# A change to a kernel

A Trainium2 kernel in raw Bass. Each change is traced through the code before it is run; then its result is given, and at the end why.

## The inputs

From the reference program:

~~~python
kernel_name = 'mk_conv_seq_d1_conv_nchw256_70c581'
~~~

The reference program's inputs, by name, type and shape:

~~~text
x: float32 [8, 256, 160, 160]
L0_conv_fusion_w: float32 [256, 1024]
L0_conv_fusion_b: float32 [256]
L0_conv_bn1_g: float32 [256]
L0_conv_bn1_b: float32 [256]
L0_conv_bn1_m: float32 [256]
L0_conv_bn1_v: float32 [256]
L0_conv_sa_w: float32 [1, 2, 7, 7]
L0_conv_ca_w1: float32 [16, 256]
L0_conv_ca_w2: float32 [256, 16]
L0_conv_proj_w: float32 [1024, 256]
L0_conv_proj_b: float32 [1024]
L0_conv_bn2_g: float32 [1024]
L0_conv_bn2_b: float32 [1024]
L0_conv_bn2_m: float32 [1024]
L0_conv_bn2_v: float32 [1024]
~~~

## The kernel

This version passes the check below. Parts that the changes do not touch are left out, as marked.

~~~python
from contextlib import ExitStack
import concourse.bass as bass
from concourse import mybir
F32 = mybir.dt.float32
F32R = mybir.dt.float32r
ALU = mybir.AluOpType
ACT = mybir.ActivationFunctionType
AX = mybir.AxisListType
P = 128
EPS = 1e-5
ROWS = [6, 6, 6, 6, 6, 5, 5] * 2
EXTRA = 7
THIRD = 40
CPX = 800
class Slot:
    def __init__(self, k, tiles, lag, nt):
        self.k = k
        self.a = k < nt
        self.turn = 1 <= k <= nt
        self.c = lag <= k < nt + lag
        self.c_next = lag <= k + 1 < nt + lag
        self.load_next = k + 1 < nt
# ... lines 23 to 25 left out
        self.kc = k - lag
        self.pc = self.kc % 2
        self.kn = self.kc + 1
# ... lines 29 to 31 left out
        self.next_is_first = self.c_next and self.kn % tiles == 0
        self.nb = self.b - 1
        self.phase = self.t if self.b >= 1 and self.t <= lag - tiles and self.nb < nt // tiles else None
def haar_block(nc, x, fusion_w, fusion_b, bn1_g, bn1_b, bn1_m, bn1_v, sa_w, ca_w1, ca_w2,
               proj_w, proj_b, bn2_g, bn2_b, bn2_m, bn2_v, out):
    B, C, H, W = x.shape
    H2, W2 = H // 2, W // 2
    CT = C // P
    TILES = len(ROWS)
    LAG = TILES + EXTRA
    NT = B * TILES
    RMAX = max(ROWS)
    PXM = RMAX * W2
    XPM = 4 * PXM
    NPX = H2 * W2
    RINGPX = 3 * THIRD * W2
    NCH = NPX // CPX
    HID = ca_w1.shape[0]
    OC = proj_w.shape[0]
    NB = OC // P
    KS = sa_w.shape[2]
    PAD = KS // 2
    NK = 2 * KS
    GROUP = 32
    RING = 4
    FIRST = [sum(ROWS[:t]) for t in range(TILES)]
# ... lines 58 to 61 left out
    map_dram = nc.dram_tensor("map_scratch", [2, NPX], F32, kind="Internal").ap()
    sig_dram = nc.dram_tensor("sig_scratch", [1, NPX], F32, kind="Internal").ap()
    def px_of(k):
        return ROWS[k % TILES] * W2
    def ring_px(b, px, n):
        half, rest = divmod(px, THIRD * W2)
        at = (2 * b + half) % 3 * THIRD * W2 + rest
        return slice(at, at + n)
    def ring(k):
        b, t = divmod(k, TILES)
        return ring_px(b, FIRST[t] * W2, px_of(k))
    def dram(v, k, i):
        b, t = divmod(k, TILES)
        return v[b, i, :, 4 * FIRST[t] * W2:4 * (FIRST[t] + ROWS[t]) * W2]
    with ExitStack() as ctx:
        def sb(name, shape, dt=F32):
            return ctx.enter_context(nc.sbuf_tensor(name, shape, dt))
        def sem(name):
            return ctx.enter_context(nc.semaphore(name))
        fused = sb("fused", [P, CT, RINGPX])
# ... lines 82 to 84 left out
        xre = sb("xre", [P, RING, XPM])
# ... lines 86 to 89 left out
        y_hi = sb("y_hi", [P, 2, CT, PXM], F32R)
        y_lo = sb("y_lo", [P, 2, CT, PXM], F32R)
        relu = sb("relu", [P, 2, PXM])
        sd = sb("sd", [P, 2, 2 * PXM])
        sm = sb("sm", [P, PXM])
        sigb = sb("sigb", [P, CPX])
        maps = sb("maps", [H2, 2, W2 + 2 * PAD])
        band = sb("band", [H2, NK, H2])
        sig = sb("sig", [H2, W2])
        ident = sb("ident", [P, P])
        blockmax = sb("blockmax", [P, NPX // GROUP])
        blocksum = sb("blocksum", [P, NPX // GROUP])
# ... lines 102 to 115 left out
        ch = sb("ch", [P, CT])
        across_all = sigb[0:NPX // GROUP // 2, 0:4 * GROUP].rearrange("p (m h j) -> p m h j", m=2, h=2)
        gates = [sigb[:, :], xre[:, RING - 1, 0:CPX]]
        mx = sd[:, 0, 0:PXM]
        turned = sd[:, 1, 0:PXM]
        turned_sum = sd[:, 0, PXM:2 * PXM]
        turned_last = sigb[:, 4 * GROUP:4 * GROUP + PXM]
        eye_pad = relu[0:W2, 0, 0:W2 + 2 * PAD]
        taps = relu[0:W2, 1, 0:NK * KS]
        cell = xin
        y_last = sd[:, 1, 0:PXM]
        last_gate = [v[:, :, :].rearrange("p a b -> p (a b)").bitcast(F32)[:, 0:NPX // 2] for v in (x_lo, x_hi)]
        stage = fused[:, 1, 2 * THIRD * W2:3 * THIRD * W2]
        stage2 = fused[:, 0, 2 * THIRD * W2:3 * THIRD * W2]
# ... lines 130 to 137 left out
        pp = [ctx.enter_context(nc.psum_tensor(f"pp{j}", [P, 512], F32)) for j in range(4)]
        pfs = ctx.enter_context(nc.psum_tensor("pfs", [P, 1024], F32))
        pf = [pfs[:, j * 512:(j + 1) * 512] for j in range(2)]
        pm = ctx.enter_context(nc.psum_tensor("pm", [P, 1024], F32))
# ... lines 142 to 177 left out
        xlo_ready = [sem(f"xlo_ready{i}") for i in range(CT)]
        x_used0 = sem("x_used0")
        f_psum = sem("f_psum")
        f_ready = sem("f_ready")
        mx_ready = sem("mx_ready")
        turned_ready = sem("turned_ready")
        blockmax_ready = sem("blockmax_ready")
        sm_ready = sem("sm_ready")
        sum_turned = sem("sum_turned")
        blocksum_ready = sem("blocksum_ready")
        across_psum = sem("across_psum")
        across_ready = sem("across_ready")
# ... lines 190 to 203 left out
        hi_ready = sem("hi_ready")
        lo_ready = sem("lo_ready")
        y_ready = sem("y_ready")
        lo_pool = sem("lo_pool")
        p_psum = sem("p_psum")
        r_ready = sem("r_ready")
        sd_ready = sem("sd_ready")
        cell_ready = sem("cell_ready")
# ... lines 212 to 215 left out
        LL, LH, HL, HH = range(4)
        GATED = {2: (0, 1), 3: (2, 3), 4: (4, 5), 5: (6, 7)}
        LAST = LAG - TILES
        def other(k):
            return 3 <= k < LAG and k % 2 == 1
        def before(k):
            return max((j for j in range(max(k - 3, 0), k) if other(j) == other(k)), default=-1)
        def bank(k, o):
            return (pp if other(k) else pf)[o]
        def need(eng, s, value):
            if value > 0:
                eng.wait_ge(s, value)
        slots = [Slot(k, TILES, LAG, NT) for k in range(NT + LAG)]
        def pairs(i, k):
            return xin[:, i, 0:4 * px_of(k)].rearrange("p (z w s) -> p s z w", w=W2, s=2)
        def halves(v, i, k):
            return v[:, i, 0:4 * px_of(k)].rearrange("p (s z w) -> p s z w", s=2, w=W2)
        def adding(kc, i):
            return kc + LAG < NT or kc + LAG - NT in GATED
        def plain_upto(g):
            return sum(not adding(*divmod(n, 2)) for n in range(g + 1))
        def span_of(k):
            t = k % TILES
            block = FIRST[t] * W2 // GROUP
            return block, block * GROUP, (FIRST[t] + ROWS[t]) * W2 - block * GROUP
        THREE = 2 * (NT - LAG)
        home = [g % 3 for g in range(THREE)]
        tail_homes = [3] + home[-3:]
        home += [tail_homes[g % 4] for g in range(2 * LAG)]
        def turns(g):
            return sum(home[n] == home[g] for n in range(g))
        def uses(g, by_dma):
            return sum(home[n] == home[g] and adding(*divmod(n, 2)) == by_dma for n in range(g + 1))
        def pooled(kc):
            return kc + LAG - 1 >= NT
        def lowers(kc):
            return sum(1 if pooled(n) else CT for n in range(kc + 1))
        def wait_lower(eng, kc):
            eng.wait_ge(lo_ready, lowers(kc))
            if pooled(kc):
                eng.wait_ge(lo_pool, kc + LAG - NT)
        block = ctx.enter_context(nc.Block())
        @block.sync
        def _(sp):
# ... lines 260 to 265 left out
            for i in range(CT):
                sp.dma_start(xin[:, i, 0:4 * px_of(0)], dram(x_v, 0, i)).then_inc(x_landed[i], 16)
            sp.dma_start(pw, proj_w.rearrange("(t p) c -> p t c", p=P)).then_inc(pw_landed, 16)
            sp.dma_start(m1, ca_w1).then_inc(mlp_landed, 16)
# ... lines 270 to 273 left out
            def load_x(k, i):
                sp.wait_ge(xlo_ready[i], k)
                sp.dma_start(xin[:, i, 0:4 * px_of(k)], dram(x_v, k, i)).then_inc(x_landed[i], 16)
            def load_residual(kc, i):
                g = 2 * kc + i
                if g == 0:
                    sp.wait_ge(wf_psum, 4)
                need(sp, stored[home[g]], 16 * turns(g))
                if g == THREE:
                    sp.wait_ge(mult_done, CT * NCH * (NT // TILES - 1))
                sp.dma_start(xre[:, home[g], 0:4 * px_of(kc)], dram(x_v, kc, i)).then_inc(xre_landed[home[g]], 16)
            def store(kc, i):
                g = 2 * kc + i
                if adding(kc, i):
                    sp.wait_ge(x_added[home[g]], 16 * uses(g, True))
                else:
                    sp.wait_ge(x_summed, plain_upto(g))
                sp.dma_start(dram(out_v, kc, i), xre[:, home[g], 0:4 * px_of(kc)]).then_inc(stored[home[g]], 16)
            def load_sig(s, c):
                if c == 0:
                    sp.wait_ge(sig_stored, 16 * (s.nb + 1))
                need(sp, mult_done, CT * (NCH * s.nb + max(c - 1, 0)))
                sp.dma_start(gates[c % 2], sig_dram[:, c * CPX:(c + 1) * CPX].to_broadcast([P, CPX])
                             ).then_inc(sigb_landed[c % 2], 16)
            def store_sig(s):
                need(sp, mult_done, CT * NCH * s.nb)
                sp.wait_ge(sig_ready, s.nb + 1)
                sp.dma_start(sig_dram.rearrange("o (h w) -> (o h) w", w=W2), sig[:, :]).then_inc(sig_stored, 16)
            def body(s):
                if s.phase in GATED and s.a:
                    if GATED[s.phase][0] == 0:
                        load_sig(s, 0)
                    load_sig(s, GATED[s.phase][1])
                if s.load_second:
                    load_x(s.k + 2, 0)
                if s.c and not s.c_is_first:
                    store(s.kc - 1, 1)
                if s.c_next and not adding(s.kn, 0):
                    load_residual(s.kn, 0)
                if s.phase in GATED and s.a and GATED[s.phase][1] + 1 < NCH:
                    load_sig(s, GATED[s.phase][1] + 1)
                if s.load_second:
                    load_x(s.k + 2, 1)
                if s.phase == 0:
                    sp.wait_ge(across_ready, 2 * (s.nb + 1))
                    for m in range(2):
                        sp.dma_start(map_dram[m:m + 1, :].rearrange("o (h p j) -> (o p) h j", h=2, j=GROUP),
                                     across_all[:, m, :, :]).then_inc(map_stored, 16)
                if s.phase == 1 and s.a:
                    store_sig(s)
                if s.c:
                    store(s.kc, 0)
                if s.c_next and not adding(s.kn, 1):
                    load_residual(s.kn, 1)
                if s.phase == 0:
                    sp.wait_ge(map_stored, 32 * (s.nb + 1))
                    need(sp, conv_psum, s.nb)
                    sp.dma_start(maps[:, :, PAD:PAD + W2], map_dram.rearrange("m (h w) -> h m w", w=W2)
                                 ).then_inc(map_landed, 16)
                if s.phase == 1 and not s.a:
                    store_sig(s)
                    for i in range(CT):
                        sp.wait_ge(xlo_ready[i], NT)
                    sp.wait_ge(f_psum, CT * NT)
                    sp.wait_ge(sig_stored, 16 * (s.nb + 1))
                    for h in range(2):
                        sp.dma_start(last_gate[h], sig_dram[:, h * NPX // 2:(h + 1) * NPX // 2].to_broadcast([P, NPX // 2])
                                     ).then_inc(last_landed[h], 16)
# ... lines 342 to 346 left out
            for p in range(RING):
                sp.wait_ge(stored[p], 16 * home.count(p))
        @block.gpsimd
        def _(gp):
            nc.gpsimd.memset(ident[:, :], 0.0).then_inc(pool_mem, 1)
            nc.gpsimd.memset(eye_pad, 0.0).then_inc(pool_mem, 1)
            nc.gpsimd.memset(maps[:, :, :], 0.0).then_inc(ones_ready, 1)
            gp.wait_ge(pool_mem, 2)
            nc.gpsimd.affine_select(out=ident[:, :], in_=ident[:, :], compare_op=ALU.not_equal, fill=1.0,
                                    base=0, pattern=[[-1, P]], channel_multiplier=1).then_inc(ident_ready, 1)
            nc.gpsimd.affine_select(out=eye_pad, in_=eye_pad, compare_op=ALU.not_equal, fill=1.0,
                                    base=PAD, pattern=[[-1, W2 + 2 * PAD]], channel_multiplier=1
                                    ).then_inc(ident_ready, 1)
            def channel_sum(s):
                k = s.k - 1
                block, px, n = span_of(k)
                here = ring_px(k // TILES, px, n)
                gp.wait_ge(f_ready, CT * (k + 1))
                if s.load_next:
                    gp.wait_ge(xlo_ready[0], s.k + 2)
                need(gp, sum_turned, k)
                nc.gpsimd.tensor_tensor(sm[:, 0:n], fused[:, 0, here], fused[:, 1, here],
                                        ALU.add).then_inc(sm_ready, 1)
            def add_x(kc, i):
                g = 2 * kc + i
                gp.wait_ge(cell_ready, 2 * (g + 1))
                nc.gpsimd.dma_start(xre[:, home[g], 0:4 * px_of(kc)], dram(x_v, kc, i), accum_op=ALU.add
                                    ).then_inc(x_added[home[g]], 16)
            def lower(kc):
                n_px = px_of(kc)
                gp.wait_ge(y_ready, kc + LAG - NT)
                gp.wait_ge(hi_ready, CT * (kc + 1))
                nc.gpsimd.tensor_tensor(y_lo[:, kc % 2, 1, 0:n_px], y_last[:, 0:n_px],
                                        y_hi[:, kc % 2, 1, 0:n_px].bitcast(F32), ALU.subtract).then_inc(lo_pool, 1)
            def sum_x(kc, i):
                g = 2 * kc + i
                gp.wait_ge(xre_landed[home[g]], 16 * uses(g, False))
                gp.wait_ge(cell_ready, 2 * (g + 1))
                for n in range(4):
                    part_of = slice(n * px_of(kc), (n + 1) * px_of(kc))
                    x = xre[:, home[g], part_of]
                    ins = nc.gpsimd.tensor_tensor(x, x, cell[:, g % 2, part_of], ALU.add)
                ins.then_inc(x_summed, 1)
            def body(s):
                if s.phase == LAST and pooled(s.kc):
                    lower(s.kc)
                if s.c and not s.c_is_first:
                    if adding(s.kc - 1, 1):
                        add_x(s.kc - 1, 1)
                    else:
                        sum_x(s.kc - 1, 1)
                if s.turn:
                    channel_sum(s)
                if s.c_next and not s.next_is_first and pooled(s.kn) and not s.a:
                    lower(s.kn)
                if s.c and adding(s.kc, 0):
                    add_x(s.kc, 0)
                elif s.c:
                    sum_x(s.kc, 0)
            for s in slots:
                body(s)
            sum_x(NT - 1, 1)
        @block.tensor
# ... lines 410 to 450 left out
            def excite_channels(s):
                pe.wait_ge(hid_ready, s.nb + 1)
                need(pe, ch_ready, s.nb)
                for i in range(CT):
                    mm = pe.matmul(excited[:, i:i + 1], excite[:, i * P:(i + 1) * P], hid_sum[:, :],
                                   start=True, stop=True)
                mm.then_inc(logit_psum, 1)
# ... lines 458 to 481 left out
            def convolve(s):
                pe.wait_ge(map_landed, 16 * (s.nb + 1))
                pe.wait_ge(band_pass, KS * NK)
                for j in range(NK):
                    mm = pe.matmul(conv, band[:, j, :], maps[:, j // KS, j % KS:j % KS + W2],
                                   start=(j == 0), stop=(j == NK - 1))
                mm.then_inc(conv_psum, 1)
            def body(s):
                if s.a:
                    fusion(s, 0)
                if s.phase == LAST and not s.a:
                    excite_channels(s)
                if s.c_is_first:
                    pe.wait_ge(f_ready, CT * (LAG - 1))
                if s.c and s.phase != LAST:
                    wait_lower(pe, s.kc)
                    project(s, 0)
                if s.a:
                    fusion(s, 1)
                if s.phase == 0:
                    pe.wait_ge(mlp_ready, 2)
                    pe.wait_ge(blockmax_ready, s.k)
                    pe.wait_ge(blocksum_ready, s.k)
                    for to, blocks in ((across_sum, blocksum), (across, blockmax)):
                        for h in range(2):
                            n = NPX // GROUP // 2
                            mm = pe.transpose(to[:, h * P:(h + 1) * P], blocks[:, h * n:(h + 1) * n], ident[:, :])
                    mm.then_inc(across_psum, 1)
                if s.phase == 1 and s.a:
                    convolve(s)
                if s.phase == LAST:
                    wait_lower(pe, s.kc)
                    project(s, 0)
                if s.c:
                    project(s, 1)
                if s.phase == 1 and not s.a:
                    convolve(s)
                if s.phase == LAST - 1:
                    pe.wait_ge(pool_ready, 2 * (s.nb + 1))
                    for i in range(CT):
                        mm = pe.matmul(squeezed, squeeze[:, i, :], pool[:, i, :], start=(i == 0), stop=(i == CT - 1))
                    mm.then_inc(hid_psum, 1)
# ... lines 524 to 528 left out
        def _(act):
            def x_upper(k, i):
                act.wait_ge(x_landed[i], 16 * (k + 1))
                need(act, *((x_used0, k) if i == 0 else (f_psum, CT * k)))
                nc.scalar.activation(halves(x_hi, i, k), pairs(i, k), ACT.Copy).then_inc(xhi_ready[i], 1)
# ... lines 534 to 546 left out
            def prepare_late():
                act.wait_ge(bias_ready, 3)
                for q in range(4):
                    act.wait_ge(wp_psum, q + 1)
                    nc.scalar.activation(wp_hi[:, q // 2, (q % 2) * 512:(q % 2 + 1) * 512], pp[q][:, :],
                                         ACT.Copy).then_inc(wphi_ready, 1)
                act.wait_ge(mlp_psum, 1)
                nc.scalar.activation(squeeze[:, :, :].rearrange("p a b -> p (a b)"), pm[:, 512:512 + CT * HID],
                                     ACT.Copy).then_inc(mlp_ready, 1)
                nc.scalar.activation(excite[:, :], pm[0:HID, 640:640 + C], ACT.Copy).then_inc(mlp_ready, 1)
            def relus(s, i):
                g = 2 * s.kc + i
                n_px = px_of(s.kc)
                for n, j in enumerate((LH, HH)):
                    act.wait_ge(p_psum, 4 * g + 1 + 2 * n)
                    need(act, sd_ready, 4 * g - 2 + 2 * n)
                    nc.scalar.activation(relu[:, n, 0:n_px], pp[j][:, 0:n_px], ACT.Relu,
                                         bias=bias2[:, j * CT + i:j * CT + i + 1]).then_inc(r_ready, 1)
            def chunk_means(s, hand):
                c = GATED[s.phase - 1][hand]
                act.wait_ge(mult_done, CT * (NCH * s.nb + c + 1))
                act.wait_ge(across_ready, 2 * (s.nb + 1))
                need(act, pool_ready, 2 * s.nb)
                for i in range(CT):
                    need(act, csum_done, CT * (NCH * s.nb + c) + i)
                    nc.scalar.activation(junk, fused[:, i, ring_px(s.nb, c * CPX, CPX)],
                                         ACT.Copy, scale=1.0 / NPX,
                                         accum_out=part[:, 0, i, c:c + 1]).then_inc(csum_done, 1)
            def spatial_gate(s):
                act.wait_ge(conv_psum, s.nb + 1)
                need(act, sig_stored, 16 * s.nb)
                nc.scalar.activation(sig[:, :], conv, ACT.Sigmoid).then_inc(sig_ready, 1)
            def upper(kc):
                n_px = px_of(kc)
                need(act, p_psum, 8 * (kc - 1))
                if pooled(kc):
                    need(act, lo_pool, kc + LAG - NT - 1)
                    act.wait_ge(sd_ready, 8 * (NT - LAG))
                    act.wait_ge(cell_ready, 4 * (NT - LAG))
                    act.wait_ge(blockmax_ready, NT)
                    nc.scalar.activation(y_last[:, 0:n_px], fused[:, 1, ring(kc)], ACT.Copy,
                                         scale=ch[:, 1:2]).then_inc(y_ready, 1)
                for i in range(CT):
                    nc.scalar.activation(y_hi[:, kc % 2, i, 0:n_px], fused[:, i, ring(kc)], ACT.Copy,
                                         scale=ch[:, i:i + 1]).then_inc(hi_ready, 1)
            def body(s):
                if s.phase == LAST:
                    act.wait_ge(hid_psum, s.nb + 1)
                    nc.scalar.activation(hid[:, :], squeezed, ACT.Relu, accum_out=hid_sum[:, :]).then_inc(hid_ready, 1)
                if s.phase == LAST:
                    act.wait_ge(logit_psum, s.nb + 1)
                    if s.c and not s.c_is_first:
                        wait_lower(act, s.kc - 1)
                    nc.scalar.activation(ch[:, :], excited, ACT.Sigmoid).then_inc(ch_ready, 1)
                    act.wait_ge(ch_ready, s.nb + 1)
                    upper(s.kc)
                means_due = s.phase is not None and s.phase - 1 in GATED
                if means_due:
                    chunk_means(s, 0)
                if s.load_next:
                    x_upper(s.k + 1, 0)
                if s.c and s.phase != LAST:
                    relus(s, 0)
                if s.c_next and not s.next_is_first and s.phase != LAST:
                    upper(s.kn)
                if means_due:
                    chunk_means(s, 1)
                if s.load_next and other(s.k) != other(s.k + 1):
                    x_upper(s.k + 1, 1)
                if s.a:
                    if s.phase == LAST:
                        wait_lower(act, s.kc)
                    for o in range(CT):
                        act.wait_ge(f_psum, CT * s.k + o + 1)
                        nc.scalar.activation(fused[:, o, ring(s.k)], bank(s.k, o)[:, 0:px_of(s.k)], ACT.Relu,
                                             bias=bias1[:, o:o + 1]).then_inc(f_ready, 1)
                if s.load_next and other(s.k) == other(s.k + 1):
                    x_upper(s.k + 1, 1)
                if s.phase == 1 and s.a:
                    spatial_gate(s)
                if s.phase == LAST:
                    relus(s, 0)
                    upper(s.kn)
                if s.c:
                    relus(s, 1)
                if s.phase == 1 and not s.a:
                    spatial_gate(s)
# ... lines 634 to 638 left out
        def _(dve):
            steps = [0]
            def link(ins):
                steps[0] += 1
                ins.then_inc(dve_step, 1)
                dve.wait_ge(dve_step, steps[0])
            def haar(o):
                w = tmp if o == 0 else tmp2
                for j in range(2):
                    nc.vector.tensor_tensor(w[:, 2 * j, :], fw[:, o, 2 * j, :], fw[:, o, 2 * j + 1, :], ALU.add)
                    ins = nc.vector.tensor_tensor(w[:, 2 * j + 1, :], fw[:, o, 2 * j, :], fw[:, o, 2 * j + 1, :],
                                                  ALU.subtract)
                link(ins)
                for r in range(2):
                    nc.vector.tensor_tensor(fh[:, o, 2 * r, :], w[:, r, :], w[:, 2 + r, :], ALU.add
                                            ).then_inc(fh_ready, 1)
                    nc.vector.tensor_tensor(fh[:, o, 2 * r + 1, :], w[:, r, :], w[:, 2 + r, :], ALU.subtract
                                            ).then_inc(fh_ready, 1)
            def scale_and_bias(v, cols):
                link(nc.vector.tensor_tensor(t1[:, 2, cols], t1[:, 2, cols], v[:, 1, :], ALU.mult))
                link(nc.vector.tensor_tensor(t1[:, 3, cols], v[:, 0, :], v[:, 3, :], ALU.subtract))
                link(nc.vector.tensor_tensor(t1[:, 3, cols], t1[:, 3, cols], t1[:, 2, cols], ALU.mult))
                link(nc.vector.tensor_tensor(t1[:, 3, cols], t1[:, 3, cols], v[:, 2, :], ALU.add))
                ins = nc.vector.tensor_scalar(t1[:, 2, cols], t1[:, 2, cols], 0.5, None, ALU.mult)
                ins.then_inc(scale_ready, 1)
            def x_lower(k, i):
                dve.wait_ge(xhi_ready[i], k + 1)
                nc.vector.tensor_tensor(halves(x_lo, i, k), pairs(i, k), halves(x_hi, i, k).bitcast(F32),
                                        ALU.subtract).then_inc(xlo_ready[i], 1)
# ... lines 668 to 688 left out
            def prepare_late():
                for q in range(4):
                    dve.wait_ge(wphi_ready, q + 1)
                    cols = slice((q % 2) * 512, (q % 2 + 1) * 512)
                    nc.vector.tensor_tensor(wp_lo[:, q // 2, cols], pp[q][:, :], wp_hi[:, q // 2, cols].bitcast(F32),
                                            ALU.subtract).then_inc(wplo_ready, 1)
            x_lower(0, 1)
            scale_and_bias(v2, slice(CT, CT + NB))
# ... lines 697 to 701 left out
            link(nc.vector.tensor_scalar(bias2, bias2, 0.5, None, ALU.mult))
            nc.vector.tensor_scalar(nbias2[:, :], bias2, -1.0, None, ALU.mult).then_inc(bias_ready, 1)
            ll, hl = bias2[:, LL * CT:LL * CT + CT], bias2[:, HL * CT:HL * CT + CT]
            nc.vector.tensor_tensor(both[:, 0, :], ll, hl, ALU.add).then_inc(bias_ready, 1)
            nc.vector.tensor_tensor(both[:, 1, :], ll, hl, ALU.subtract).then_inc(bias_ready, 1)
            dve.wait_ge(bias_ready, 3)
            def bands(dy):
                for j in range(NK):
                    at = (j // KS * KS + dy) * KS + j % KS
                    tap = taps[:, at:at + 1]
                    eye = eye_pad[:, dy:dy + H2]
                    if dy == 0:
                        ins = nc.vector.tensor_scalar(band[:, j, :], eye, tap, None, ALU.mult)
                    else:
                        if j == 0:
                            dve.wait_ge(band_pass, NK * dy)
                        ins = nc.vector.scalar_tensor_tensor(band[:, j, :], eye, tap, band[:, j, :],
                                                             ALU.mult, ALU.add)
                    ins.then_inc(band_pass, 1)
            def butterfly(s, i, n):
                both_rows = slice(0, 2 * px_of(s.kc))
                return pfs[:, both_rows] if n == 1 and not s.a else sd[:, n, both_rows]
            def butterflies(s, i):
                g = 2 * s.kc + i
                n_px = px_of(s.kc)
                if s.a and i == 1:
                    dve.wait_ge(turned_ready, s.k + 1)
                    dve.wait_ge(blockmax_ready, s.k + 1)
                if s.turn and (i == 1 or s.phase == LAST):
                    dve.wait_ge(blocksum_ready, s.k)
                if not s.a:
                    dve.wait_ge(f_ready, CT * NT)
                for n, j in enumerate((LL, HL)):
                    dve.wait_ge(p_psum, 4 * g + 2 + 2 * n)
                    dve.wait_ge(r_ready, 2 * g + 1 + n)
                    rows = butterfly(s, i, n).rearrange("p (y e w) -> p y e w", e=2, w=W2)
                    p = pp[j][:, 0:n_px].rearrange("p (y w) -> p y w", w=W2)
                    q = relu[:, n, 0:n_px].rearrange("p (y w) -> p y w", w=W2)
                    need(dve, cell_ready, 2 * g)
                    low = nbias2[:, j * CT + i:j * CT + i + 1]
                    nc.vector.scalar_tensor_tensor(rows[:, :, 0, :], p, low, q, ALU.max, ALU.add
                                                   ).then_inc(sd_ready, 1)
                    nc.vector.scalar_tensor_tensor(rows[:, :, 1, :], p, low, q, ALU.max, ALU.subtract
                                                   ).then_inc(sd_ready, 1)
            def cells(s, i):
                g = 2 * s.kc + i
                n_px = px_of(s.kc)
                dve.wait_ge(sd_ready, 4 * (g + 1))
                if adding(s.kc, i):
                    need(dve, stored[home[g]], 16 * turns(g))
                    to = xre[:, home[g], 0:4 * n_px]
                else:
                    dve.wait_ge(xlo_ready[CT - 1], NT)
                    need(dve, x_summed, plain_upto(g - 2))
                    to = cell[:, g % 2, 0:4 * n_px]
                px = to.rearrange("p (y w c) -> p y w c", w=W2, c=2)
                s0, s1 = (butterfly(s, i, n).rearrange("p (y w) -> p y w", w=W2) for n in range(2))
                for c, op in enumerate((ALU.add, ALU.subtract)):
                    nc.vector.scalar_tensor_tensor(px[:, :, :, c], s0, both[:, c, i:i + 1], s1, ALU.add, op
                                                   ).then_inc(cell_ready, 1)
            def gate(s, c):
                if s.a:
                    dve.wait_ge(sigb_landed[c % 2], 16 * (NCH // 2 * s.nb + c // 2 + 1))
                    g = gates[c % 2]
                else:
                    h, at = divmod(c, NCH // 2)
                    dve.wait_ge(last_landed[h], 16)
                    g = last_gate[h][:, at * CPX:(at + 1) * CPX]
                if c == 0:
                    need(dve, pool_ready, 2 * s.nb)
                for i in range(CT):
                    f = fused[:, i, ring_px(s.nb, c * CPX, CPX)]
                    nc.vector.tensor_tensor_reduce(f, f, g, 1.0, 0.0, ALU.mult, ALU.max,
                                                   part[:, 1, i, c:c + 1]).then_inc(mult_done, 1)
            def lower(kc):
                n_px = px_of(kc)
                for i in range(1 if pooled(kc) else CT):
                    dve.wait_ge(hi_ready, CT * kc + i + 1)
                    nc.vector.scalar_tensor_tensor(y_lo[:, kc % 2, i, 0:n_px], fused[:, i, ring(kc)],
                                                   ch[:, i:i + 1], y_hi[:, kc % 2, i, 0:n_px].bitcast(F32),
                                                   ALU.mult, ALU.subtract).then_inc(lo_ready, 1)
            def channel_max(s):
                block, px, n = span_of(s.k)
                here = ring_px(s.b, px, n)
                dve.wait_ge(f_ready, CT * (s.k + 1))
                if s.c:
                    dve.wait_ge(cell_ready, 4 * s.kc + 2)
                nc.vector.tensor_tensor(mx[:, 0:n], fused[:, 0, here], fused[:, 1, here], ALU.max
                                        ).then_inc(mx_ready, 1)
            def turn(s):
                block, px, n = span_of(s.k)
                blocks = -(-n // GROUP)
                dve.wait_ge(mx_ready, s.k + 1)
                need(dve, blockmax_ready, s.k)
                nc.vector.transpose(turned[:, 0:blocks * GROUP], mx[:, 0:blocks * GROUP]).then_inc(turned_ready, 1)
                dve.wait_ge(turned_ready, s.k + 1)
                need(dve, across_psum, s.b)
                nc.vector.tensor_reduce(blockmax[:, block:block + blocks],
                                        turned[:, 0:blocks * GROUP].rearrange("p (n c) -> p n c", c=GROUP),
                                        AX.X, ALU.max).then_inc(blockmax_ready, 1)
            def turn_sums(s):
                block, px, n = span_of(s.k - 1)
                blocks = -(-n // GROUP)
                dve.wait_ge(sm_ready, s.k)
                if s.phase == 0:
                    to = turned_last
                    need(dve, mult_done, CT * NCH * s.nb)
                else:
                    to = turned_sum
                    if s.c:
                        need(dve, cell_ready, 4 * s.kc if s.phase == LAST else 4 * s.kc + 2)
                need(dve, blocksum_ready, s.k - 1)
                nc.vector.transpose(to[:, 0:blocks * GROUP], sm[:, 0:blocks * GROUP]).then_inc(sum_turned, 1)
                dve.wait_ge(sum_turned, s.k)
                need(dve, across_psum, (s.k - 1) // TILES)
                nc.vector.tensor_reduce(blocksum[:, block:block + blocks],
                                        to[:, 0:blocks * GROUP].rearrange("p (n c) -> p n c", c=GROUP),
                                        AX.X, ALU.add).then_inc(blocksum_ready, 1)
            def spatial_maps(s):
                dve.wait_ge(across_psum, s.nb + 1)
                need(dve, mult_done, CT * NCH * s.nb)
                for m, (groups, op) in enumerate(((across_sum, ALU.add), (across, ALU.max))):
                    nc.vector.tensor_reduce(across_all[:, m, :, :],
                                            groups.rearrange("p (h a j) -> p h j a", h=2, j=GROUP),
                                            AX.X, op).then_inc(across_ready, 1)
            def pool_chunks(s):
                dve.wait_ge(csum_done, CT * NCH * (s.nb + 1))
                dve.wait_ge(mult_done, CT * NCH * (s.nb + 1))
                nc.vector.tensor_reduce(pool[:, :, 0], part[:, 0, :, :], AX.X, ALU.add).then_inc(pool_ready, 1)
                nc.vector.tensor_reduce(pool[:, :, 1], part[:, 1, :, :], AX.X, ALU.max).then_inc(pool_ready, 1)
            def body(s):
                ahead = s.phase == LAST
                if s.load_next:
                    x_lower(s.k + 1, 0)
                if ahead and not s.a:
                    lower(s.kc)
                elif s.c and not ahead:
                    butterflies(s, 0)
                    if s.phase == 0:
                        turn_sums(s)
                    if s.phase == LAST - 1:
                        pool_chunks(s)
                    cells(s, 0)
                if s.c_next and not s.next_is_first and not ahead:
                    lower(s.kn)
                if s.phase == LAST - 1 and not s.c:
                    pool_chunks(s)
                if s.turn and not (s.phase == 0 and s.c):
                    turn_sums(s)
                if s.phase in GATED:
                    gate(s, GATED[s.phase][0])
                if ahead:
                    butterflies(s, 0)
                    cells(s, 0)
                    if s.c_next:
                        lower(s.kn)
                if s.load_next and other(s.k) != other(s.k + 1):
                    x_lower(s.k + 1, 1)
                if s.a:
                    channel_max(s)
                if s.load_next and other(s.k) == other(s.k + 1):
                    x_lower(s.k + 1, 1)
                if s.a:
                    turn(s)
                if s.phase == 0:
                    spatial_maps(s)
                if s.c_next and s.next_is_first and s.load_next:
                    lower(s.kn)
                if s.c:
                    butterflies(s, 1)
                    cells(s, 1)
                if 1 <= s.k <= KS:
                    bands(s.k - 1)
                if s.phase in GATED:
                    gate(s, GATED[s.phase][1])
            dve.wait_ge(taps_landed, 16)
# ... lines 878 to 885 left out
_INS = ["x"] + ["L0_conv_" + n for n in (
    "fusion_w", "fusion_b", "bn1_g", "bn1_b", "bn1_m", "bn1_v", "sa_w", "ca_w1", "ca_w2",
    "proj_w", "proj_b", "bn2_g", "bn2_b", "bn2_m", "bn2_v")]
def kernel(**inputs):
# ... lines 890 to 895 left out
    for name in _INS:
        a = _np.ascontiguousarray(inputs[name])
        arrays[f"in_{name}_dram"] = a
        args.append(nc.dram_tensor(f"in_{name}_dram", a.shape, _mybir.dt.from_np(a.dtype), kind="ExternalInput").ap())
    shape = inputs["x"].shape
    args.append(nc.dram_tensor("out_0_dram", shape, _mybir.dt.float32, kind="ExternalOutput").ap())
# ... lines 902 to 905 left out
~~~

## The check

Each version is built for the chip and then run in the instruction-level simulator with its race detector on. The run must end, and the outputs must be finite and agree with the reference within bounds. A version can fail by a data race, a semaphore race, a deadlock, NaN or inf, wrong values, a read of memory that it has not written, or a refusal by the build. The simulator fills memory that was never written with NaN and refuses most reads of bytes that still belong to an earlier tile.

## Change 1, to the kernel above

~~~diff
--- before.py
+++ after.py
@@ -91,7 +91,7 @@
         y_lo = sb("y_lo", [P, 2, CT, PXM], F32R)
         relu = sb("relu", [P, 2, PXM])
         sd = sb("sd", [P, 2, 2 * PXM])
-        sm = sb("sm", [P, PXM])
+        y_full = sb("y_full", [P, PXM])
         sigb = sb("sigb", [P, CPX])
         maps = sb("maps", [H2, 2, W2 + 2 * PAD])
         band = sb("band", [H2, NK, H2])
@@ -116,14 +116,12 @@
         ch = sb("ch", [P, CT])
         across_all = sigb[0:NPX // GROUP // 2, 0:4 * GROUP].rearrange("p (m h j) -> p m h j", m=2, h=2)
         gates = [sigb[:, :], xre[:, RING - 1, 0:CPX]]
-        mx = sd[:, 0, 0:PXM]
-        turned = sd[:, 1, 0:PXM]
-        turned_sum = sd[:, 0, PXM:2 * PXM]
-        turned_last = sigb[:, 4 * GROUP:4 * GROUP + PXM]
+        stats = xre[:, RING - 1, 2 * PXM:4 * PXM]
+        turned = sd[:, 0, :]
+        turned_last = xre[:, RING - 1, 0:2 * PXM]
         eye_pad = relu[0:W2, 0, 0:W2 + 2 * PAD]
         taps = relu[0:W2, 1, 0:NK * KS]
         cell = xin
-        y_last = sd[:, 1, 0:PXM]
         last_gate = [v[:, :, :].rearrange("p a b -> p (a b)").bitcast(F32)[:, 0:NPX // 2] for v in (x_lo, x_hi)]
         stage = fused[:, 1, 2 * THIRD * W2:3 * THIRD * W2]
         stage2 = fused[:, 0, 2 * THIRD * W2:3 * THIRD * W2]
@@ -179,11 +177,9 @@
         x_used0 = sem("x_used0")
         f_psum = sem("f_psum")
         f_ready = sem("f_ready")
-        mx_ready = sem("mx_ready")
-        turned_ready = sem("turned_ready")
+        stats_ready = sem("stats_ready")
+        stats_turned = sem("stats_turned")
         blockmax_ready = sem("blockmax_ready")
-        sm_ready = sem("sm_ready")
-        sum_turned = sem("sum_turned")
         blocksum_ready = sem("blocksum_ready")
         across_psum = sem("across_psum")
         across_ready = sem("across_ready")
@@ -231,7 +227,7 @@
         def halves(v, i, k):
             return v[:, i, 0:4 * px_of(k)].rearrange("p (s z w) -> p s z w", s=2, w=W2)
         def adding(kc, i):
-            return kc + LAG < NT or kc + LAG - NT in GATED
+            return kc + LAG < NT or 2 <= kc + LAG - NT < LAST
         def plain_upto(g):
             return sum(not adding(*divmod(n, 2)) for n in range(g + 1))
         def span_of(k):
@@ -240,20 +236,15 @@
             return block, block * GROUP, (FIRST[t] + ROWS[t]) * W2 - block * GROUP
         THREE = 2 * (NT - LAG)
         home = [g % 3 for g in range(THREE)]
-        tail_homes = [3] + home[-3:]
+        tail_homes = home[-3:] + [3]
         home += [tail_homes[g % 4] for g in range(2 * LAG)]
         def turns(g):
             return sum(home[n] == home[g] for n in range(g))
         def uses(g, by_dma):
             return sum(home[n] == home[g] and adding(*divmod(n, 2)) == by_dma for n in range(g + 1))
-        def pooled(kc):
-            return kc + LAG - 1 >= NT
-        def lowers(kc):
-            return sum(1 if pooled(n) else CT for n in range(kc + 1))
         def wait_lower(eng, kc):
-            eng.wait_ge(lo_ready, lowers(kc))
-            if pooled(kc):
-                eng.wait_ge(lo_pool, kc + LAG - NT)
+            eng.wait_ge(lo_ready, kc + 1)
+            eng.wait_ge(lo_pool, kc + 1)
         block = ctx.enter_context(nc.Block())
         @block.sync
         def _(sp):
@@ -279,7 +270,9 @@
                 if g == 0:
                     sp.wait_ge(wf_psum, 4)
                 need(sp, stored[home[g]], 16 * turns(g))
-                if g == THREE:
+                if g == THREE + 3:
+                    sp.wait_ge(blocksum_ready, NT)
+                    sp.wait_ge(blockmax_ready, NT)
                     sp.wait_ge(mult_done, CT * NCH * (NT // TILES - 1))
                 sp.dma_start(xre[:, home[g], 0:4 * px_of(kc)], dram(x_v, kc, i)).then_inc(xre_landed[home[g]], 16)
             def store(kc, i):
@@ -357,16 +350,17 @@
             nc.gpsimd.affine_select(out=eye_pad, in_=eye_pad, compare_op=ALU.not_equal, fill=1.0,
                                     base=PAD, pattern=[[-1, W2 + 2 * PAD]], channel_multiplier=1
                                     ).then_inc(ident_ready, 1)
-            def channel_sum(s):
+            def channel_stats(s):
                 k = s.k - 1
                 block, px, n = span_of(k)
                 here = ring_px(k // TILES, px, n)
                 gp.wait_ge(f_ready, CT * (k + 1))
                 if s.load_next:
                     gp.wait_ge(xlo_ready[0], s.k + 2)
-                need(gp, sum_turned, k)
-                nc.gpsimd.tensor_tensor(sm[:, 0:n], fused[:, 0, here], fused[:, 1, here],
-                                        ALU.add).then_inc(sm_ready, 1)
+                need(gp, stats_turned, k)
+                for m, op in enumerate((ALU.add, ALU.max)):
+                    nc.gpsimd.tensor_tensor(stats[:, m * PXM:m * PXM + n], fused[:, 0, here], fused[:, 1, here], op
+                                            ).then_inc(stats_ready, 1)
             def add_x(kc, i):
                 g = 2 * kc + i
                 gp.wait_ge(cell_ready, 2 * (g + 1))
@@ -374,9 +368,9 @@
                                     ).then_inc(x_added[home[g]], 16)
             def lower(kc):
                 n_px = px_of(kc)
-                gp.wait_ge(y_ready, kc + LAG - NT)
+                gp.wait_ge(y_ready, kc + 1)
                 gp.wait_ge(hi_ready, CT * (kc + 1))
-                nc.gpsimd.tensor_tensor(y_lo[:, kc % 2, 1, 0:n_px], y_last[:, 0:n_px],
+                nc.gpsimd.tensor_tensor(y_lo[:, kc % 2, 1, 0:n_px], y_full[:, 0:n_px],
                                         y_hi[:, kc % 2, 1, 0:n_px].bitcast(F32), ALU.subtract).then_inc(lo_pool, 1)
             def sum_x(kc, i):
                 g = 2 * kc + i
@@ -388,7 +382,7 @@
                     ins = nc.gpsimd.tensor_tensor(x, x, cell[:, g % 2, part_of], ALU.add)
                 ins.then_inc(x_summed, 1)
             def body(s):
-                if s.phase == LAST and pooled(s.kc):
+                if s.phase == LAST:
                     lower(s.kc)
                 if s.c and not s.c_is_first:
                     if adding(s.kc - 1, 1):
@@ -396,13 +390,17 @@
                     else:
                         sum_x(s.kc - 1, 1)
                 if s.turn:
-                    channel_sum(s)
-                if s.c_next and not s.next_is_first and pooled(s.kn) and not s.a:
+                    channel_stats(s)
+                if s.c_next and not s.next_is_first and not s.a:
                     lower(s.kn)
                 if s.c and adding(s.kc, 0):
                     add_x(s.kc, 0)
                 elif s.c:
                     sum_x(s.kc, 0)
+                if s.c_next and not s.next_is_first and s.a:
+                    if s.load_next:
+                        gp.wait_ge(xlo_ready[1], s.k + 2)
+                    lower(s.kn)
             for s in slots:
                 body(s)
             sum_x(NT - 1, 1)
@@ -579,13 +577,9 @@
             def upper(kc):
                 n_px = px_of(kc)
                 need(act, p_psum, 8 * (kc - 1))
-                if pooled(kc):
-                    need(act, lo_pool, kc + LAG - NT - 1)
-                    act.wait_ge(sd_ready, 8 * (NT - LAG))
-                    act.wait_ge(cell_ready, 4 * (NT - LAG))
-                    act.wait_ge(blockmax_ready, NT)
-                    nc.scalar.activation(y_last[:, 0:n_px], fused[:, 1, ring(kc)], ACT.Copy,
-                                         scale=ch[:, 1:2]).then_inc(y_ready, 1)
+                need(act, lo_pool, kc)
+                nc.scalar.activation(y_full[:, 0:n_px], fused[:, 1, ring(kc)], ACT.Copy,
+                                     scale=ch[:, 1:2]).then_inc(y_ready, 1)
                 for i in range(CT):
                     nc.scalar.activation(y_hi[:, kc % 2, i, 0:n_px], fused[:, i, ring(kc)], ACT.Copy,
                                          scale=ch[:, i:i + 1]).then_inc(hi_ready, 1)
@@ -705,10 +699,11 @@
             nc.vector.tensor_tensor(both[:, 0, :], ll, hl, ALU.add).then_inc(bias_ready, 1)
             nc.vector.tensor_tensor(both[:, 1, :], ll, hl, ALU.subtract).then_inc(bias_ready, 1)
             dve.wait_ge(bias_ready, 3)
-            def bands(dy):
-                for j in range(NK):
-                    at = (j // KS * KS + dy) * KS + j % KS
-                    tap = taps[:, at:at + 1]
+            def bands(s):
+                due = [2 if px_of(k) < PXM else 9 for k in range(TILES)]
+                for at in range(sum(due[1:s.k]), min(sum(due[1:s.k + 1]), KS * NK)) if s.k < TILES else ():
+                    dy, j = divmod(at, NK)
+                    tap = taps[:, (j // KS * KS + dy) * KS + j % KS:][:, 0:1]
                     eye = eye_pad[:, dy:dy + H2]
                     if dy == 0:
                         ins = nc.vector.tensor_scalar(band[:, j, :], eye, tap, None, ALU.mult)
@@ -724,11 +719,9 @@
             def butterflies(s, i):
                 g = 2 * s.kc + i
                 n_px = px_of(s.kc)
-                if s.a and i == 1:
-                    dve.wait_ge(turned_ready, s.k + 1)
-                    dve.wait_ge(blockmax_ready, s.k + 1)
-                if s.turn and (i == 1 or s.phase == LAST):
+                if s.turn and i == 1:
                     dve.wait_ge(blocksum_ready, s.k)
+                    dve.wait_ge(blockmax_ready, s.k)
                 if not s.a:
                     dve.wait_ge(f_ready, CT * NT)
                 for n, j in enumerate((LL, HL)):
@@ -775,48 +768,33 @@
                                                    part[:, 1, i, c:c + 1]).then_inc(mult_done, 1)
             def lower(kc):
                 n_px = px_of(kc)
-                for i in range(1 if pooled(kc) else CT):
-                    dve.wait_ge(hi_ready, CT * kc + i + 1)
-                    nc.vector.scalar_tensor_tensor(y_lo[:, kc % 2, i, 0:n_px], fused[:, i, ring(kc)],
-                                                   ch[:, i:i + 1], y_hi[:, kc % 2, i, 0:n_px].bitcast(F32),
-                                                   ALU.mult, ALU.subtract).then_inc(lo_ready, 1)
-            def channel_max(s):
-                block, px, n = span_of(s.k)
-                here = ring_px(s.b, px, n)
-                dve.wait_ge(f_ready, CT * (s.k + 1))
-                if s.c:
-                    dve.wait_ge(cell_ready, 4 * s.kc + 2)
-                nc.vector.tensor_tensor(mx[:, 0:n], fused[:, 0, here], fused[:, 1, here], ALU.max
-                                        ).then_inc(mx_ready, 1)
+                dve.wait_ge(hi_ready, CT * kc + 1)
+                nc.vector.scalar_tensor_tensor(y_lo[:, kc % 2, 0, 0:n_px], fused[:, 0, ring(kc)], ch[:, 0:1],
+                                               y_hi[:, kc % 2, 0, 0:n_px].bitcast(F32),
+                                               ALU.mult, ALU.subtract).then_inc(lo_ready, 1)
             def turn(s):
-                block, px, n = span_of(s.k)
-                blocks = -(-n // GROUP)
-                dve.wait_ge(mx_ready, s.k + 1)
-                need(dve, blockmax_ready, s.k)
-                nc.vector.transpose(turned[:, 0:blocks * GROUP], mx[:, 0:blocks * GROUP]).then_inc(turned_ready, 1)
-                dve.wait_ge(turned_ready, s.k + 1)
-                need(dve, across_psum, s.b)
-                nc.vector.tensor_reduce(blockmax[:, block:block + blocks],
-                                        turned[:, 0:blocks * GROUP].rearrange("p (n c) -> p n c", c=GROUP),
-                                        AX.X, ALU.max).then_inc(blockmax_ready, 1)
-            def turn_sums(s):
                 block, px, n = span_of(s.k - 1)
                 blocks = -(-n // GROUP)
-                dve.wait_ge(sm_ready, s.k)
+                dve.wait_ge(stats_ready, 2 * s.k)
                 if s.phase == 0:
                     to = turned_last
                     need(dve, mult_done, CT * NCH * s.nb)
                 else:
-                    to = turned_sum
+                    to = turned
                     if s.c:
-                        need(dve, cell_ready, 4 * s.kc if s.phase == LAST else 4 * s.kc + 2)
+                        dve.wait_ge(cell_ready, 4 * s.kc + 2)
                 need(dve, blocksum_ready, s.k - 1)
-                nc.vector.transpose(to[:, 0:blocks * GROUP], sm[:, 0:blocks * GROUP]).then_inc(sum_turned, 1)
-                dve.wait_ge(sum_turned, s.k)
+                need(dve, blockmax_ready, s.k - 1)
+                both_maps = slice(0, PXM + blocks * GROUP)
+                nc.vector.transpose(to[:, both_maps], stats[:, both_maps]).then_inc(stats_turned, 1)
+                dve.wait_ge(stats_turned, s.k)
                 need(dve, across_psum, (s.k - 1) // TILES)
-                nc.vector.tensor_reduce(blocksum[:, block:block + blocks],
-                                        to[:, 0:blocks * GROUP].rearrange("p (n c) -> p n c", c=GROUP),
-                                        AX.X, ALU.add).then_inc(blocksum_ready, 1)
+                for m, (result, op, ready) in enumerate(((blocksum, ALU.add, blocksum_ready),
+                                                         (blockmax, ALU.max, blockmax_ready))):
+                    nc.vector.tensor_reduce(result[:, block:block + blocks],
+                                            to[:, m * PXM:m * PXM + blocks * GROUP].rearrange("p (n c) -> p n c",
+                                                                                              c=GROUP),
+                                            AX.X, op).then_inc(ready, 1)
             def spatial_maps(s):
                 dve.wait_ge(across_psum, s.nb + 1)
                 need(dve, mult_done, CT * NCH * s.nb)
@@ -833,36 +811,27 @@
                 ahead = s.phase == LAST
                 if s.load_next:
                     x_lower(s.k + 1, 0)
+                if s.load_next and other(s.k) != other(s.k + 1):
+                    x_lower(s.k + 1, 1)
                 if ahead and not s.a:
                     lower(s.kc)
-                elif s.c and not ahead:
+                if s.c:
                     butterflies(s, 0)
                     if s.phase == 0:
-                        turn_sums(s)
+                        turn(s)
                     if s.phase == LAST - 1:
                         pool_chunks(s)
                     cells(s, 0)
-                if s.c_next and not s.next_is_first and not ahead:
+                if s.c_next and not s.next_is_first:
                     lower(s.kn)
                 if s.phase == LAST - 1 and not s.c:
                     pool_chunks(s)
                 if s.turn and not (s.phase == 0 and s.c):
-                    turn_sums(s)
+                    turn(s)
                 if s.phase in GATED:
                     gate(s, GATED[s.phase][0])
-                if ahead:
-                    butterflies(s, 0)
-                    cells(s, 0)
-                    if s.c_next:
-                        lower(s.kn)
-                if s.load_next and other(s.k) != other(s.k + 1):
-                    x_lower(s.k + 1, 1)
-                if s.a:
-                    channel_max(s)
                 if s.load_next and other(s.k) == other(s.k + 1):
                     x_lower(s.k + 1, 1)
-                if s.a:
-                    turn(s)
                 if s.phase == 0:
                     spatial_maps(s)
                 if s.c_next and s.next_is_first and s.load_next:
@@ -870,8 +839,7 @@
                 if s.c:
                     butterflies(s, 1)
                     cells(s, 1)
-                if 1 <= s.k <= KS:
-                    bands(s.k - 1)
+                bands(s)
                 if s.phase in GATED:
                     gate(s, GATED[s.phase][1])
             dve.wait_ge(taps_landed, 16)
~~~

### Trace

1. The hunks, in order.
 - Buffers: `sm` goes and `y_full` [P, PXM] comes. `mx`, `turned_sum` and `y_last` go. `stats` and `turned_last` lie in xre slot 3, and `turned` is `sd[:, 0, :]`.
 - Semaphores: four go, replaced by `stats_ready` and `stats_turned`.
 - `adding` covers tail phases 2..6, and `tail_homes` puts slot 3 last. `pooled` and `lowers` go, and `wait_lower` counts kc + 1 on both semaphores.
 - SP: the slot 3 wait moves to g == THREE + 3.
 - Pool: `channel_stats` computes sum and max, and Pool lowers channel tile 1 for every kc.
 - ACT: `upper` always writes `y_full`.
 - DVE: `bands(s)` is spread by a `due` list. The waits in `butterflies` change, `lower` handles only i = 0, `turn` is merged, and the body is reordered.

2. Sizes. `ROWS` sums to 80 = H2. NCH is 8 by `GATED`, and CPX = 800 gives NPX = 6400, so W2 = 80, PXM = 480, TILES = 14, LAG = 21 and LAST = 7. An xre slot holds 1920 words.

3. Are `stats`, `turned_last` and `gates[1]` disjoint where they must be? `stats` is words 960..1919, `turned_last` 0..959 and `gates[1]` 0..799. `turned_last` is written in phase 0 after `need(dve, mult_done, CT * NCH * s.nb)`, so the previous block's gates have been consumed. The next load into `gates[1]` comes behind `sp.wait_ge(sig_stored, ...)`. That follows conv, the maps, `across_ready`, and PE's waits on `blockmax_ready` and `blocksum_ready`. The two uses are ordered.

4. Does the merged transpose read unwritten words? For t = 5, n = 400 and blocks = 13, so it reads 0..895 of `stats`. Words 400..479 and 880..895 were written by tiles 0..4 with n = 480. Block 87 gets a partly stale result, but tile 6 starts at block 87 with n = 416 and recomputes it. The values end up right.

5. Stats handshake. Pool increments `stats_ready` twice per slot and DVE waits for 2 * s.k. Pool waits `stats_turned` >= k before overwriting. In slot 1 the values are 2 and 0; in slot 14 they are 28 and 13. The order is closed by `need(gp, stats_turned, k)`.

6. Does `sd` have a WAR hazard now that `butterflies(s, 0)` has lost its LAST wait? In slot 21 it writes `sd[:, 0]`, which slot 20's reduces read. It waits on `p_psum`, which follows PE's `wait_lower` for kc = 0. `lower(0)` is issued on DVE in slot 20 after `turn`, and the Trainium skill describes VectorE's queue as strict FIFO. The kernel's own `haar` relies on the last of several DVE increments covering the earlier ones. In later slots, `turn` waits `cell_ready` >= 4 * kc + 2, and `butterflies(s, 1)` waits on both reduce semaphores.

7. Home slots. With NT = 56 as a sample, THREE = 70, and homes 70..73 are 1, 2, 0, 3. Slot 3 is first loaded for g = 73, in slot 56. That load waits for `blocksum_ready` and `blockmax_ready` at NT and for the earlier multiplies. g = 70 reuses g = 67's slot, whose store is issued earlier on SP in slot 55. g = 72 reuses g = 69's, stored at the start of slot 56. The new `adding` range feeds `uses` and `plain_upto` alike, so the counts agree.

8. Pool lowering, middle trip k = 35, kc = 14. ACT `upper(14)` needs `lo_pool` >= 14, and `lower(13)` ran on Pool in slot 33. Pool's `lower(14)` opens slot 35. DVE issued its own `lower(14)` in slot 34. ACT's `wait_lower(act, 14)` is then met. `lower(15)` on Pool waits `xlo_ready[1]` >= 37. That comes from DVE's `x_lower(36, 1)` after `turn`, which needs `channel_stats`, issued earlier on Pool. No cycle appears. `y_full` is protected by `need(act, lo_pool, kc)`.

9. Reordered DVE body in LAST. `butterflies(s, 0)` precedes `x_lower(36, 1)`. It waits for PE `project(14, 0)` and ACT `relus`. ACT gets there after `x_upper(36, 1)`, whose load waits `xlo_ready[1]` >= 36, a slot 34 product. Fusion 35 uses x lowered in slot 34. That closes. In the tail, k = 63, `lower(42)` runs on DVE before the butterflies and on Pool at the slot's start. That closes too.

10. `bands(s)`. The lines are `due = [2 if px_of(k) < PXM else 9 for k in range(TILES)]` and `range(sum(due[1:s.k]), min(sum(due[1:s.k + 1]), KS * NK)) if s.k < TILES else ()`.
 - `due` is [9, 9, 9, 9, 9, 2, 2] twice, 98 in total with `due[0]`.
 - Slot 0: both sums are 0, so nothing is issued.
 - Slot 1: range(0, 9). Slot 2: range(9, 18).
 - Slot 4 ends at 36, slot 6 at 40, slot 11 at 85.
 - Slot 13: range(87, 89). Slot 14 on: empty.
 So 89 band instructions are issued in all, because `due[0]` is sliced away.

11. Is 89 enough? PE's `convolve` has `pe.wait_ge(band_pass, KS * NK)`, with NK = 2 * KS. For KS = 5 this is 50 and is met; for KS = 7 it is 98 and is not. KS comes from `sa_w.shape[2]`. The full `due` sum is exactly 98 = 7 * 14, so the schedule is evidently sized for KS = 7, the customary spatial attention kernel. The old code issued NK per slot for slots 1..KS, reaching KS * NK. Nine increments are then missing, and no other printed line increments `band_pass`.

12. Consequence with KS = 7. In slot 15, phase 1, PE stops at 98 with the semaphore at 89. `conv_psum` never rises, so ACT stops in `spatial_gate`, SP in `store_sig`, and DVE soon after for lack of x or gate data. This happens on every schedule.

13. Within `bands`, the RMW order is kept by `dve.wait_ge(band_pass, NK * dy)` at each j = 0. `relu` holds `eye_pad` and `taps` undisturbed until slot 21. The slice `[:, 0:1]` gives a legal per-partition scalar.

14. Weighing. Buffer reuse, homes and Pool lowering close on printed waits; the riskiest of them is step 6. The band count is short by `due[0]`. Given KS = 7, the expected first failure is a hang of PE in the first `convolve`, before any output of wrong value. The remaining doubt is a smaller KS, under which the version would likely pass.

Verdict before the run: it deadlocks (chance of passing: 10 in 100).

### Result

The version was refused by the build.

~~~text
AssertionError: tensor_tensor on nc.gpsimd: max with in0 dt.float32, in1 dt.float32 and out dt.float32 has no Pool-engine datapath: with a floating-point out the Pool engine runs only pow, or add, subtract and mult on floating-point inputs (neuron-cc: NCC_IBIR766 "the Pool engine only supports pow/add/subtract/mult for float TensorTensor", or NCC_IXCG966 / NCC_IXCG083 when in0 is a 32- or 64-bit integer); use nc.vector.tensor_tensor
  line 342, in haar_block: @block.gpsimd
  line 405, in _: body(s)
  line 393, in body: channel_stats(s)
  line 362, in channel_stats: nc.gpsimd.tensor_tensor(stats[:, m * PXM:m * PXM + n], fused[:, 0, here], fused[:, 1, here], op
~~~

## Trying a fix

The message refuses the Pool `tensor_tensor` in `channel_stats`: max with float32 inputs and a float32 output has no Pool datapath, which offers pow, add, subtract and mult. The loop `for m, op in enumerate((ALU.add, ALU.max))` set it off by moving the old DVE maximum to Pool; its add is legal. A repair can produce the maximum on VectorE in the second half of `stats`, ordered after the fused tile and before the merged transpose. Putting it at the head of `turn` keeps the Pool sum, the single transpose and the new buffers. `stats_ready` then counts one sum per slot and `max_ready` the DVE result. Step 11 also found that `due[0]` is skipped: the schedule stops at 89, while `convolve` needs 98 if KS is 7, as is likely. Slot 13 can issue the remainder.

~~~diff
--- before.py
+++ after.py
@@ -180,4 +180,5 @@
         stats_ready = sem("stats_ready")
         stats_turned = sem("stats_turned")
+        max_ready = sem("max_ready")
         blockmax_ready = sem("blockmax_ready")
         blocksum_ready = sem("blocksum_ready")
@@ -359,7 +360,6 @@
                     gp.wait_ge(xlo_ready[0], s.k + 2)
                 need(gp, stats_turned, k)
-                for m, op in enumerate((ALU.add, ALU.max)):
-                    nc.gpsimd.tensor_tensor(stats[:, m * PXM:m * PXM + n], fused[:, 0, here], fused[:, 1, here], op
-                                            ).then_inc(stats_ready, 1)
+                nc.gpsimd.tensor_tensor(stats[:, 0:n], fused[:, 0, here], fused[:, 1, here], ALU.add
+                                        ).then_inc(stats_ready, 1)
             def add_x(kc, i):
                 g = 2 * kc + i
@@ -702,5 +702,6 @@
             def bands(s):
                 due = [2 if px_of(k) < PXM else 9 for k in range(TILES)]
-                for at in range(sum(due[1:s.k]), min(sum(due[1:s.k + 1]), KS * NK)) if s.k < TILES else ():
+                end = KS * NK if s.k == TILES - 1 else min(sum(due[1:s.k + 1]), KS * NK)
+                for at in range(sum(due[1:s.k]), end) if s.k < TILES else ():
                     dy, j = divmod(at, NK)
                     tap = taps[:, (j // KS * KS + dy) * KS + j % KS:][:, 0:1]
@@ -776,5 +777,10 @@
                 block, px, n = span_of(s.k - 1)
                 blocks = -(-n // GROUP)
-                dve.wait_ge(stats_ready, 2 * s.k)
+                here = ring_px((s.k - 1) // TILES, px, n)
+                dve.wait_ge(f_ready, CT * s.k)
+                nc.vector.tensor_tensor(stats[:, PXM:PXM + n], fused[:, 0, here], fused[:, 1, here], ALU.max
+                                        ).then_inc(max_ready, 1)
+                dve.wait_ge(max_ready, s.k)
+                dve.wait_ge(stats_ready, s.k)
                 if s.phase == 0:
                     to = turned_last
~~~

The maximum now runs on an engine that has it. The previous `turn` already waited `stats_turned`, so its transpose has finished reading the half being rewritten. The added `f_ready` wait was implied by the Pool result, so no cycle is added. One semaphore is new, within the number that the change freed. The band range reaches `KS * NK` by slot 13. The main risk is a race that the build refusal hid, in the reused `xre` slot or the reordered body. Chance of passing: 74 in 100.

The patched version passed the check.

The run confirms that the build accepts the kernel with the maximum on VectorE and that the check passes; the patched version was not run on a chip. The patch cures the fault for the check. It gives up the move of the maximum to Pool. The maximum could instead be issued on VectorE in the previous slot, after that slot's `turn`, near where `channel_max` stood before the change; this was not run. The band hunk was not run alone.

## Why change 1 failed

The rule comes from the message and concerns the op together with its dtypes: a Pool `tensor_tensor` that exists for float add does not thereby exist for float max. The Trainium skill's GPSIMD page lists elementwise add, mul and max on a tile as about 2× slower there, which reads as if max were available; the message rules it out for these dtypes. Before the change `channel_max` took the maximum on VectorE, and the printed Pool `tensor_tensor` calls used add and subtract.

On a chip. The build refuses this version, so no program exists and nothing reaches a chip.

The trace in hindsight. No step tested whether each Pool instruction's op is legal. Step 1 noted that "`channel_stats` computes sum and max", and step 5 checked its semaphore counts, taking `ALU.max` on Pool as available. The printed code gave the hint, since its maximum went through `nc.vector.tensor_tensor`.

Steps 10 and 11 hold by recount: in slots 1 to 13, nine full tiles give 81 and four short ones 8, so 89. With KS = 7, `convolve` waits for 98. The patched version lets slot 13 issue whatever remains up to `KS * NK`, so it has no shortfall for any KS. The hang of step 12 was not run. The build refusal is met before it in any case, so the ranking in step 14 was wrong. Its remark that the version would likely pass with a smaller KS was wrong too, since the refusal does not depend on KS.

Step 6 closed partly on VectorE's FIFO order and on what `haar` does. FIFO is issue order, and the Trainium skill's VectorE page warns that a same-engine read after write with no semaphore is not safe. Step 6 asks about a write after a read, with a wait that comes back through PE, so the warning does not show its conclusion false. The patched version leaves those lines as they were, and the check passed with its race detector on.

To carry over. When elementwise work moves from VectorE to Pool, check each op with its input and output dtypes against what the build accepts on Pool, including every op a loop passes in, before tracing semaphores. Here float add and subtract were accepted and float max was refused.
